# A change to a kernel

A Trainium2 kernel in raw Bass. Each change is traced through the code before it is run; then its result is given, and at the end why.

## The inputs

From the reference program:

~~~python
kernel_name = 'mk_early_fusion_d1_tok_img768_r4_b1e296'
~~~

The reference program's inputs, by name, type and shape:

~~~text
x: float32 [16, 64, 64, 3]
txt: float32 [16, 128, 192]
L0_tok_gamma: float32 [3840]
L0_tok_beta: float32 [3840]
L0_tok_W: float32 [3840, 192]
L0_tok_b: float32 [192]
L0_attn_w_attn: float32 [192, 576]
L0_attn_b_attn: float32 [576]
L0_attn_w_proj: float32 [192, 192]
L0_attn_b_proj: float32 [192]
L0_ffn_router_w: float32 [8, 192]
L0_ffn_w1: float32 [8, 192, 768]
L0_ffn_w2: float32 [8, 768, 192]
~~~

## The kernel

This version passes the check below. Parts that the changes do not touch are left out, as marked.

~~~python
from contextlib import ExitStack
import concourse.bass as bass
from concourse import mybir
F32 = mybir.dt.float32
F16 = mybir.dt.float16
I32 = mybir.dt.int32
U32 = mybir.dt.uint32
ALU = mybir.AluOpType
ACT = mybir.ActivationFunctionType
AX = mybir.AxisListType.X
P = 128
B, TXT, IMG, D = 16, 128, 16, 192
S = TXT + IMG
N = B * S
HEADS, DH = 12, 16
PAIRS = HEADS // 2
STK = 2 * 3 * DH
AUG = STK + 2
E, DFF, TOPK = 8, 768, 2
FC = DFF // P
NT = N // P
SR = 2 * P
REGION = N + SR
SPARE = E * REGION
SLOTS = (N * TOPK - E) // SR + E
ROW = 196
ROW_ID, ROW_GATE = 192, 193
HALO = 18 * 18 * 3
TG = 10
CH, CK = 40, 54 + 48
EPS_TOK, EPS_LN = 1e-3, 1e-5
AREA = 17250
STEPS = B // 2
NBLK = -(-3 * S // 32)
XT_AT = 7
OP_AT = 4
SHIFTS = ((1, 1), (1, 0), (1, 2), (0, 1), (2, 1))
C_ID, C_UP = 0, 128
C_LOQ, C_LOK = 256, 257
C_Z = 258
C_VM = 260
C_DESC = 272
C_ER = 280
C_TID = 288
C_SLOT = C_TID + 2 * NT
C_TRI = C_SLOT + SLOTS + 1
NCONST = C_TRI + E * E
def build_program(nc, halo, txt, tok_w, tok_gb, rows, bvt, bqk, w_attn, w_proj, router, w1, w2, consts, out):
    with ExitStack() as ctx:
        def sb(name, shape, dt):
            return ctx.enter_context(nc.sbuf_tensor(name, shape, dt))
        def sem(name):
            return ctx.enter_context(nc.semaphore(name))
        bank = [ctx.enter_context(nc.psum_tensor(f"bank{i}", [P, 512], F32)) for i in range(8)]
        routed = nc.dram_tensor("routed_rows", [SPARE + SR, ROW], F32, kind="Internal")
        expert_out = nc.dram_tensor("expert_out", [N * TOPK, D], F32, kind="Internal")
# ... lines 57 to 62 left out
        scrap = sb("scrap", [1, 1], F32)
# ... lines 64 to 70 left out
        rw = sb("rw", [P, 4, E], F16)
        w1s = sb("w1s", [P, E, 4, DFF], F16)
        w2s = sb("w2s", [P, E, 2, FC * D], F16)
        h1 = sb("h1", [P, NT, D], F32)
        xt = sb("xt", [P, 3, N], F16)
        stage = sb("stage", [P, 3, 4 * D], F32)
        mv = sb("mv", [P, NT, 2], F32)
        ve = sb("ve", [P, NT], F32)
        rs = sb("rs", [P, NT], F32)
        bst = sb("bst", [P, 2, 10, 6], F32)
        bst_tiles = bst[:].rearrange("p u k s -> p (u k) s")
        xn32 = sb("xn32", [P, 2, D], F32)
        area = sb("area", [P, AREA], F32)
        def cut(cols, at):
            return area[:, at[0] - cols:at[0]]
        def region(cursor, cols):
            cursor[0] += cols
            assert cursor[0] <= AREA, cursor
            return area[:, cursor[0] - cols:cursor[0]]
# ... lines 90 to 93 left out
        XG = 4
# ... lines 95 to 99 left out
        SW = PAIRS * 2 * S
        def stack(cursor):
            return region(cursor, SW // 2)[0:AUG, :].bitcast(F16).rearrange("p (r u t) -> p r u t", r=PAIRS, u=2)
# ... lines 103 to 107 left out
        rowb = region(cc, 4 * ROW).rearrange("p (u k w) -> p u k w", u=2, k=2)
# ... lines 109 to 112 left out
        top = region(cc, 16).rearrange("p (u e) -> p u e", u=2)
# ... lines 114 to 116 left out
        pr = region(cc, 16).rearrange("p (u e) -> p u e", u=2)
        oh = region(cc, 32).rearrange("p (u k e) -> p u k e", u=2, k=2)
        place = region(cc, 16).rearrange("p (u e) -> p u e", u=2)
        hit = region(cc, 32).rearrange("p (u k e) -> p u k e", u=2, k=2)
# ... lines 121 to 127 left out
        pt = [region(aa, HEADS * S).rearrange("p (h t) -> p h t", h=HEADS) for _ in range(2)]
# ... lines 129 to 136 left out
        x2 = region(aa, 2 * 3 * P // 2).bitcast(F16).rearrange("p (u c t) -> p u c t", u=2, c=3)
        a16 = region(aa, 8).bitcast(F16).rearrange("p (u e) -> p u e", u=2)
        pos = region(aa, 4).bitcast(U32).rearrange("p (u k) -> p u k", u=2)
        assert aa[0] <= ta[0], (aa, ta)
        ctab = pt[0].rearrange("p h t -> p (h t)")
        ea = [0]
        xr = [region(ea, 2 * ROW).rearrange("p (h w) -> p h w", h=2) for _ in range(4)]
        xe = [region(ea, 3 * SR // 2).bitcast(F16).rearrange("p (c t) -> p c t", c=3) for _ in range(2)]
        g32 = [region(ea, 2 * SR) for _ in range(3)]
        gh = [region(ea, FC * SR // 2).bitcast(F16) for _ in range(2)]
        gl = [region(ea, FC * SR // 2).bitcast(F16) for _ in range(2)]
        yb = [region(ea, 2 * D).rearrange("p (h d) -> p h d", h=2) for _ in range(4)]
        yk = [region(ea, 2 * D) for _ in range(4)]
        of = [region(ea, D) for _ in range(4)]
        itab = sb("itab", [1, 128], I32)
        (ld_c, ld_halo, ld_tw, ld_row, ld_txt, ld_wa, ld_wp, ld_st, pads_in, slot_in, yk_in, out_st) = [sem(n) for n in (
            "ld_c", "ld_halo", "ld_tw", "ld_row", "ld_txt", "ld_wa", "ld_wp", "ld_st", "pads_in", "slot_in", "yk_in", "out_st")]
        slot_ld = [sem(f"slot_ld{i}") for i in range(4)]
        y_st = [sem(f"y_st{i}") for i in range(4)]
        yk_ld = [sem(f"yk_ld{i}") for i in range(4)]
        ld_txts = [sem(f"ld_txt{i}") for i in range(2)]
        ld_tws = [sem(f"ld_tw{i}") for i in range(4)]
        ld_stage = [sem(f"ld_stage{i}") for i in range(4)]
        names = ("pe_tt pe_tm pe_xt pe_P pe_S pe_A pe_V pe_ST pe_PV pe_OP pe_T pe_R pe_K pe_cnt pe_mT pe_up pe_L2 "
                 "ac_tg ac_hm ac_aux ac_exp ac_sm ac_hl ac_gh ac_g ac_misc ac_xt ac_vt ac_x2 ac_split dv_vb dv_wp pe_bv "
                 "dv_pre dv_var0 dv_patch dv_tg dv_hl0 dv_xt dv_st dv_kz dv_qz dv_S dv_n dv_h dv_var dv_hl dv_x2 dv_l dv_A "
                 "dv_pos dv_tab dv_mT dv_gl dv_y dv_out dv_link "
                 "po_xrep po_rs0 po_rs po_row po_split po_link po_const po_wqk row_st").split()
        sm_ = {n: sem(n) for n in names}
        class Link:
            def __init__(self, eng, semaphore):
                self.eng, self.sem, self.base, self.n = eng, semaphore, 0, 0
            def put(self, ins):
                self.n += 1
                ins.then_inc(self.sem, 1)
                return self.base + self.n
            def __call__(self, ins, alone=False):
                wait(self.eng, self.sem, self.put(ins), alone)
        def wait(eng, name, value, alone=False):
            if isinstance(value, int) and value <= 0:
                return
            if alone and not isinstance(value, int):
                eng.wait_ge(ld_c, 16)
            eng.wait_ge(sm_[name] if isinstance(name, str) else name, value)
        def inc(ins, name, by=1):
            ins.then_inc(sm_[name], by)
        def halo_rows(t, shift, rb):
            dr, dc = SHIFTS[shift]
            at = (2 * rb + dr) * 54 + 3 * dc
            return patch[:, t, at:at + CK]
        def attention(step, eng, tally=None):
            step(eng, 0, 0)
            if tally:
                first = tally.base + tally.n
            with eng.Fori(0, (STEPS - 2) // 2) as j:
                if tally:
                    per = tally.per
                    tally.base, tally.n = j * per + first, 0
                step(eng, j * 2 + 1, 1)
                step(eng, j * 2 + 2, 0)
                if tally:
                    assert tally.n == per, (tally.n, per)
            if tally:
                tally.base, tally.n = first + per * ((STEPS - 2) // 2), 0
            step(eng, STEPS - 1, 1)
        PARTS = ((0, DFF, w1s, 0, 0), (1, DFF, w1s, 2, 0), (2, 4 * D, w2s, 0, 0), (0, 2 * D, w2s, 0, 4 * D))
        block = ctx.enter_context(nc.Block())
        @block.sync
        def _(sp):
# ... lines 206 to 208 left out
            def token_weights(g):
                sp.dma_start(tokw[:, TG * g:TG * g + TG, :], tok_w[:, TG * g:TG * g + TG, :]).then_inc(ld_tws[g], 16)
# ... lines 211 to 240 left out
            sp.wait_ge(sm_["dv_tab"], 1)
            twice = padrow.rearrange("p (o w) -> p o w", o=1).broadcast_to([P, 2, ROW])
            sp.dma_start(routed[SPARE:SPARE + SR, :].rearrange("(p h) w -> p h w", h=2), twice).then_inc(pads_in, 16)
            for e in range(E):
                r = nc.sync.value_load(itab[0:1, 64 + e:65 + e], min_val=0, max_val=SPARE - SR)
                sp.dma_start(routed[bass.ds(r, SR), :].rearrange("(p h) w -> p h w", h=2), twice).then_inc(pads_in, 16)
            sp.wait_ge(pads_in, 16 * (E + 1))
            sp.wait_ge(sm_["row_st"], 16 * 4 * (STEPS + 1))
            def slot(s, p):
                r = nc.sync.value_load(itab[0:1, bass.ds(s, 1)], min_val=0, max_val=SPARE)
                if not isinstance(s, int) or s >= 4:
                    sp.wait_ge(y_st[p], (s - p) * 8)
                sp.dma_start(xr[p], routed[bass.ds(r, SR), :].rearrange("(p h) w -> p h w", h=2)).then_inc(slot_ld[p], 16)
            for s in range(6):
                slot(s, s % 4)
            with sp.Fori(0, (SLOTS - 5) // 4) as j:
                for n in range(4):
                    slot(j * 4 + (6 + n), (6 + n) % 4)
            for p in range(4):
                sp.wait_ge(y_st[p], 32 * len(range(p, SLOTS, 4)))
            ykv = expert_out.rearrange("(t k) d -> t (k d)", k=2)
            with sp.Fori(0, 4) as j:
                for p in range(4):
                    wait(sp, "dv_out", j * 4, alone=True)
                    sp.dma_start(yk[p], ykv[bass.ds(j * 4 * S + (p * S + IMG), P), :]).then_inc(yk_ld[p], 16)
            sp.wait_ge(sm_["dv_out"], 14)
            for i in range(2):
                v = ykv.rearrange("(i b t) w -> i b t w", i=2, t=S)[i, :, 0:IMG, :]
                for b in range(8):
                    sp.dma_start(yk[i][16 * b:16 * b + 16, :], v[b]).then_inc(yk_ld[i], 16)
        @block.tensor
        def _(pe):
            mm = nc.tensor.matmul
            pe.wait_ge(ld_c, 16)
            def transposes(c):
                if c == 0:
                    pe.wait_ge(sm_["dv_patch"], 2)
                wait(pe, "dv_tg" if c % 2 == 0 else "ac_tg", c // 2)
                for t in range(2):
                    last = nc.tensor.transpose(bank[c % 2][0:CK, P * t:P * t + P], halo_rows(t, c // 8, c % 8), ident)
                inc(last, "pe_tt")
# ... lines 282 to 376 left out
            def out_project(i, u, src):
                for j in range(3):
                    last = mm(bank[u][:, 0:D], src(j), wp[:, j, :], start=j == 0, stop=j == 2)
                inc(last, "pe_OP")
            def post_t(i):
                wait(pe, "dv_hl", i + 1)
                wait(pe, "dv_pos", i)
                for u in range(2):
                    o = bank[7][:].bitcast(F16)[:, 3 * P * u:3 * P * u + 3 * P]
                    r = rowb[:, u, 0, 0:D].bitcast(F16)
                    nc.tensor.transpose(o[:, 0:P], r[:, 0:P], id16[:])
                    nc.tensor.transpose(o[:, P:2 * P], r[:, 2 * P:3 * P], id16[:])
                    last = nc.tensor.transpose(o[:, 2 * P:3 * P], r[:, P:2 * P], id16[:])
                inc(last, "pe_T")
            def post_router(i):
                wait(pe, "ac_x2", i + 1)
                for u in range(2):
                    for n, (t, k) in enumerate(((0, 0), (0, 1), (1, 0), (2, 2), (2, 3))):
                        last = mm(bank[7][:, 384 + 8 * u:392 + 8 * u], x2[:, u, t, :], rw[:, k, :], start=n == 0, stop=n == 4)
                inc(last, "pe_R")
            def post_rank(i):
                wait(pe, "dv_A", i + 1)
                for u in range(2):
                    o = bank[7][:, 400 + 8 * u:408 + 8 * u]
                    mm(o, up16[:], a16[:, u, :], start=True, stop=False)
                    if u:
                        mm(o, ones16[:], a16[:, 0, :], start=False, stop=False)
                    last = mm(o, ones16[:], acc16, start=False, stop=True)
                inc(last, "pe_K")
# ... lines 406 to 457 left out
            wait(pe, "dv_h", 2 * STEPS)
            for u in range(2):
                out_project(STEPS, u, lambda j: oti[:, j, u, :])
            for i in (STEPS - 1, STEPS):
                post_t(i)
                post_router(i)
                post_rank(i)
            wait(pe, "dv_pos", STEPS + 1)
            inc(mm(bank[7][0:1, 416:424], ones16[:, 0:1], acc16, start=True, stop=True), "pe_cnt")
            def experts_of(s, n):
                return nc.values_load_multi_w_load_instructions(itab[0:1, bass.ds(s + 72, n)], engines=[nc.tensor.engine],
                                                                min_val=0, max_val=E - 1)[1]
# ... lines 470 to 519 left out
        def _(act):
# ... lines 521 to 524 left out
            def to_xt(i):
                for u in range(2):
                    wait(act, "pe_xt", 2 * i + u + 1)
                    src = bank[4 + 2 * (i % 2) + u][:].bitcast(F16)[:, 0:3 * P].rearrange("p (c t) -> p c t", c=3)
                    inc(actf(xt[:, :, (2 * i + u) * S:(2 * i + u) * S + TXT], src, ACT.Copy), "ac_xt")
# ... lines 530 to 546 left out
            def low_half(i, chunks):
                for c in chunks:
                    wait(act, "pe_P", i * 12 + (c + 1))
                    wait(act, "dv_st", i * 12 + (c - 1))
                    inc(actf(hm[c % 2], bank[c % 2][0:STK, 0:2 * S], ACT.Identity, bias=bqlo[:, c:c + 1],
                             scale=cst[0:STK, C_LOQ + c // PAIRS:C_LOQ + c // PAIRS + 1]), "ac_hm")
            def aux(i, par, u):
                wait(act, "pe_A", i * 2 + u + 1)
                for k in range(2):
                    last = actf(qs[par][STK:AUG, 3 * k:3 * k + 3, u, :], bank[4 + k][STK:AUG, 0:3 * S].rearrange("p (r t) -> p r t", r=3), ACT.Copy)
                inc(last, "ac_aux")
# ... lines 558 to 568 left out
            def value_rows(i):
                wait(act, "pe_V", i * 2 + 1)
                wait(act, "pe_PV", i * 2)
                inc(actf(vts[:, :, 0:DH], bank[2][:, 0:2 * D].rearrange("p (h d) -> p h d", h=2 * HEADS), ACT.Copy), "ac_vt")
            def post_x2(i):
                wait(act, "pe_T", i + 1)
                inc(actf(x2.rearrange("p u c t -> p (u c t)"), bank[7][:].bitcast(F16)[:, 0:6 * P], ACT.Copy), "ac_x2")
            def post_exp(i):
                wait(act, "dv_l", i + 1)
                inc(actf(pr, lg, ACT.Exp), "ac_sm")
            def split_high(e, n):
                slot_, size, dst, k, at = PARTS[n]
                wait(act, ld_stage[n], e * (32 if n == 1 else 16) + (32 if n == 1 else 16))
                hi = dst[:, bass.ds(e, 1), k, at:at + size].rearrange("p a f -> p (a f)")
                inc(actf(hi, stage[:, slot_, 0:size], ACT.Copy), "ac_split")
# ... lines 584 to 609 left out
                    post_exp(i - 1)
            attention(step, act)
            split_high(STEPS - 1, 3)
            for i in (STEPS - 1, STEPS):
                post_x2(i)
                post_exp(i)
            nc.scalar.preload_act_table(ACT.Gelu_apprx_tanh)
            def gelus(s, q):
                for b in range(3):
                    wait(act, "pe_up", s * 3 + (b + 1))
                    if b == 0:
                        wait(act, "pe_L2", s - 1)
                    wait(act, "dv_gl", s * 3 + (b - 2))
                    src = bank[3 * q + b][:, 0:2 * SR]
                    actf(gh[q][:, 2 * SR * b:2 * SR * b + 2 * SR], src, ACT.Gelu_apprx_tanh)
                    inc(actf(g32[b], src, ACT.Gelu_apprx_tanh), "ac_g")
            for s in range(5):
                gelus(s, s % 2)
            with act.Fori(0, (SLOTS - 5) // 4) as j:
                for n in range(4):
                    gelus(j * 4 + (5 + n), (5 + n) % 2)
            with act.Fori(0, 4) as j:
                for p in range(4):
                    wait(act, "dv_out", j * 4 + (p + 1))
                    act.dma_start(out.rearrange("b t d -> (b t) d")[bass.ds(j * 4 * S + (p * S + IMG), P), :], of[p]).then_inc(out_st, 16)
            for i in range(2):
                wait(act, "dv_out", 16 + i + 1)
                for b in range(8):
                    act.dma_start(out[8 * i + b, 0:IMG, :], of[i][16 * b:16 * b + 16, :]).then_inc(out_st, 16)
            act.wait_ge(out_st, 16 * (16 + 16))
        @block.vector
        def _(dve):
            v = nc.vector
# ... lines 643 to 663 left out
            def tile_stats(t):
                return v.bn_stats(bst_tiles[:, t, :], h1[:, t, :])
            def tile_variances(tiles):
                for t in tiles:
                    last = v.bn_aggr(mv[:, t, :], bst_tiles[:, t, :])
                link(last)
                a, b = tiles[0], tiles[-1] + 1
                inc(v.tensor_scalar(ve[:, a:b], mv[:, a:b, 1], EPS_LN, None, ALU.add), "dv_var0")
# ... lines 672 to 712 left out
                last = v.tensor_copy(xt[:, c, :].rearrange("p (b t) -> p b t", b=B)[:, 0:8, TXT:S], src)
            inc(last, "dv_xt")
            wait(dve, "po_const", 2)
            def norm_stats(tiles, n):
                for u in range(n):
                    last = v.bn_stats(bst[:, u, 0, :], tiles(u))
                link(last)
                v.memset(scrap[:], 0.0)
                for u in range(n):
                    last = v.bn_aggr(mv[:, u, :], bst[:, u, 0, :])
                link(last)
                return v.tensor_scalar(ve[:, 0:n], mv[:, 0:n, 1], EPS_LN, None, ALU.add)
            def stacks(i, par, chunks):
                for c in chunks:
                    wait(dve, "ac_hm", i * 12 + (c + 1))
                    dst = (qs, ks)[c // PAIRS][par][0:STK, c % PAIRS, :, :].rearrange("p u t -> p (u t)")
                    inc(v.scalar_tensor_tensor(dst, bank[c % 2][0:STK, 0:2 * S], bq[:, c:c + 1], hm[c % 2], ALU.add, ALU.subtract), "dv_st")
            def separate(which, i, par, u):
                src, dst, name = (ks, kz, "dv_kz") if which == "k" else (qs, qz, "dv_qz")
                if which == "q":
                    wait(dve, "ac_aux", i * 2 + u + 1)
                else:
                    wait(dve, "dv_st", i * 12 + 12)
                    wait(dve, "pe_ST", i * 14 + 7 * u - 7 if u else i * 14 - 7)
                for h in range(2):
                    last = v.tensor_scalar(dst[u][:, h, :, :], src[par][:, :, u, :], cst[0:AUG, C_Z + h:C_Z + h + 1], None, ALU.mult)
                if which == "k":
                    for h in range(2):
                        last = v.tensor_scalar(kzi[u][:, :, h, :], ks[par][:, :, u, TXT:S], cst[0:AUG, C_Z + h:C_Z + h + 1], None, ALU.mult)
                inc(last, name)
# ... lines 743 to 761 left out
            def normalise(i, u, part, before):
                if 1 <= part <= 3:
                    wait(dve, "dv_link", before)
                if part == 0:
                    wait(dve, "pe_PV", i * 2 + u + 1)
                    last = v.transpose(rden, bank[6][:, 0:32 * NBLK])
                elif part == 1:
                    last = v.reciprocal(rec, rden.rearrange("p (k b) -> p k b", b=32)[:, :, DH:DH + 1].rearrange("p k o -> p (k o)"))
                elif part == 2:
                    last = v.transpose(rden, rec.rearrange("p (k o) -> p k o", o=1).broadcast_to([P, NBLK, 32]))
                elif part == 3:
                    wait(dve, "pe_OP", i * 2 + (u - 1))
                    inc(v.tensor_tensor(ot[u].rearrange("p j t -> p (j t)"), bank[6][:, 0:3 * S], rden[:, 0:3 * S], ALU.mult), "dv_n")
                    return
                else:
                    wait(dve, "dv_n", i * 2 + u + 1)
                    dst = oti.rearrange("p j i (b t) -> p j (i b) t", b=8)[:, :, bass.ds(i * 2 + u, 1), :].rearrange("p j b t -> p j (b t)")
                    last = v.tensor_copy(dst, ot[u][:, :, TXT:S])
                return link.put(last)
            def residual(i, u):
                wait(dve, "pe_OP", i * 2 + u + 1)
                t = h1[:, bass.ds(i * 2 + u, 1), :].rearrange("p a d -> p (a d)")
                inc(v.tensor_tensor(t, bank[u][:, 0:D], t, ALU.add), "dv_h")
            def post_stats(i):
                wait(dve, "dv_h", i * 2 + 2, alone=True)
                inc(norm_stats(lambda u: h1[:, bass.ds(i * 2 + u, 1), :].rearrange("p a d -> p (a d)"), 2), "dv_var")
            def post_rows(i):
                wait(dve, "po_rs", i + 1)
                for u in range(2):
                    t = h1[:, bass.ds(i * 2 + u, 1), :].rearrange("p a d -> p (a d)")
                    last = v.tensor_scalar(xn32[:, u, :], t, mv[:, u, 0:1], rs[:, u:u + 1], ALU.subtract, ALU.mult)
                link(last)
                dve.wait_ge(sm_["row_st"], i * 64) if not (isinstance(i, int) and i == 0) else None
                link(v.tensor_copy(rowb[:, :, 0, 0:D].bitcast(F16)[:, :, 0:D], xn32[:]))
                r = rowb[:, :, 0, 0:D].bitcast(F16)
                v.tensor_tensor(r[:, :, D:2 * P], xn32[:, :, P:D], r[:, :, P:D], ALU.subtract)
                inc(v.tensor_tensor(r[:, :, 2 * P:3 * P], xn32[:, :, 0:P], r[:, :, 0:P], ALU.subtract), "dv_hl")
            def const8(c, shape):
                ap = cst[:, c:c + E]
                return (ap.rearrange("p (o e) -> p o e", o=1) if len(shape) == 3 else ap.rearrange("p (o q e) -> p o q e", o=1, q=1)).broadcast_to(shape)
            def route(i, part, before):
                if part:
                    wait(dve, "dv_link", before)
                l = bank[7][:, 384:400].rearrange("p (u e) -> p u e", u=2)
                if part == 0:
                    wait(dve, "pe_R", i + 1)
                if part < 2:
                    v.memset(scrap[:], 0.0)
                if part == 0:
                    for u in range(2):
                        last = v.max(top[:, u, :], l[:, u, :])
                elif part == 1:
                    for u in range(2):
                        last = v.max_index(topi[:, u, :], top[:, u, :], l[:, u, :])
                elif part == 2:
                    inc(v.tensor_tensor(lg, top, top[:, :, 0:1].broadcast_to([P, 2, E]), ALU.subtract), "dv_l")
                    last = v.tensor_copy(topf, topi[:, :, 0:2])
                elif part == 3:
                    last = v.tensor_tensor(oh, const8(C_SLOT, [P, 2, 2, E]),
                                           topf.rearrange("p u (k o) -> p u k o", o=1).broadcast_to([P, 2, 2, E]), ALU.is_equal)
                elif part == 4:
                    last = v.tensor_tensor(a16, oh[:, :, 0, :], oh[:, :, 1, :], ALU.add)
                    inc(v.memset(scrap[:], 0.0), "dv_A")
                elif part == 5:
                    wait(dve, "ac_sm", i + 1)
                    last = v.tensor_reduce(den, pr, AX, ALU.add)
                elif part == 6:
                    last = v.reciprocal(den, den)
                else:
                    wait(dve, "po_row", i + 1)
                    last = v.tensor_tensor(rowb[:, :, :, ROW_GATE:ROW_GATE + 1].rearrange("p u k o -> p u (k o)"), pr[:, :, 0:2],
                                           den.rearrange("p (u o) -> p u o", o=1).broadcast_to([P, 2, 2]), ALU.mult)
                return link.put(last)
            def post_pos(i):
                wait(dve, "pe_K", i + 1)
                link(v.tensor_tensor(place, bank[7][:, 400:416].rearrange("p (u e) -> p u e", u=2), const8(C_ER, [P, 2, E]), ALU.add))
                v.tensor_tensor(acc16, acc16, a16[:, 0, :], ALU.add)
                link(v.tensor_tensor(hit, oh, place.rearrange("p u (o e) -> p u o e", o=1).broadcast_to([P, 2, 2, E]), ALU.mult))
                v.tensor_tensor(acc16, acc16, a16[:, 1, :], ALU.add)
                with nc.allow_low_precision(reason="one term of each sum is not zero, a whole number"):
                    inc(v.tensor_reduce(pos, hit, AX, ALU.add), "dv_pos")
            stacks(0, 0, range(12))
            separate("k", 0, 0, 0)
            separate("k", 0, 0, 1)
# ... lines 846 to 893 left out
                    post_pos(i - 1)
            link.per = 44
            attention(step, dve, link)
            def post(i):
                at = None
                for part in range(8):
                    at = route(i, part, at)
                post_pos(i)
            at = None
            for part in range(5):
                at = normalise(STEPS - 1, 1, part, at)
            wait(dve, "dv_link", at)
            residual(STEPS - 1, 1)
            post_stats(STEPS - 1)
            post_rows(STEPS - 1)
            residual(STEPS, 0)
            residual(STEPS, 1)
            post(STEPS - 1)
            post_stats(STEPS)
            post_rows(STEPS)
            post(STEPS)
            wait(dve, "pe_cnt", 1)
            wait(dve, "dv_pos", STEPS + 1)
            cnt, til, cum, fl = ctab[0:1, 0:8], ctab[0:1, 8:16], ctab[0:1, 16:24], ctab[0:1, 24:32]
# ... lines 918 to 926 left out
            NS = SLOTS + 1
# ... lines 928 to 942 left out
            def low_g(s, q, b):
                wait(dve, "ac_g", s * 3 + (b + 1))
                at = slice(2 * SR * b, 2 * SR * b + 2 * SR)
                inc(v.tensor_tensor(gl[q][:, at], g32[b], gh[q][:, at], ALU.subtract), "dv_gl")
            def slot_x(s, q):
                wait(dve, "pe_mT", s + 1)
                wait(dve, "pe_up", s * 3 - 3)
                inc(v.tensor_copy(xe[q].rearrange("p c t -> p (c t)"), bank[6][:].bitcast(F16)[:, 0:3 * SR]), "dv_mT")
            def slot_y(s, p):
                wait(dve, "pe_L2", s + 1)
                if not isinstance(s, int) or s >= 4:
                    dve.wait_ge(y_st[p], (s - p) * 8)
                for h in range(2):
                    last = v.tensor_scalar(yb[p][:, h, :], bank[7][:, D * h:D * h + D], xr[p][:, h, ROW_GATE:ROW_GATE + 1], None, ALU.mult)
                inc(last, "dv_y")
            def slot_step(s, p):
                low_g(s, p % 2, 0)
                slot_x(s + 1, (p + 1) % 2)
                low_g(s, p % 2, 1)
                low_g(s, p % 2, 2)
                if not isinstance(s, int) or s:
                    slot_y(s - 1, (p - 1) % 4)
# ... lines 965 to 968 left out
                for n in range(4):
                    slot_step(j * 4 + (5 + n), (5 + n) % 4)
            slot_y(SLOTS - 1, (SLOTS - 1) % 4)
            def finish(t, p, uses):
                dve.wait_ge(yk_ld[p], uses)
                res = h1[:, bass.ds(t, 1), :].rearrange("p a d -> p (a d)")
                link(v.tensor_tensor(yk[p][:, 0:D], yk[p][:, 0:D], yk[p][:, D:2 * D], ALU.add))
                inc(v.tensor_tensor(of[p], res, yk[p][:, 0:D], ALU.add), "dv_out")
            n0 = link.base + link.n
            with dve.Fori(0, 4) as j:
                link.base, link.n = j * 4 + n0, 0
                for p in range(4):
                    if p == 0:
                        dve.wait_ge(out_st, j * 64)
                    finish(j * 4 + p, p, j * 16 + 16)
            link.base, link.n = n0 + 16, 0
            dve.wait_ge(out_st, 16 * 16)
            for i in range(2):
                finish(16 + i, i, 4 * 16 + 8 * 16)
        @block.gpsimd
        def _(pool):
            g = nc.gpsimd
            link = Link(pool, sm_["po_link"])
            link(g.memset(nhalf[:], -0.5))
            def powers(a, b):
                return g.tensor_tensor(rs[:, a:b], ve[:, a:b], nhalf[:, 0:b - a], ALU.pow)
# ... lines 995 to 1034 left out
            def image_rows(i):
                wait(pool, "pe_V", i * 2, alone=True)
                for u in range(2):
                    for c in range(3):
                        src = xt[:, c:c + 1, bass.ds((i * 2 + u) * S + TXT, IMG)].broadcast_to([P, 8, IMG])
                        last = g.tensor_copy(xrep[u][:, c, :].rearrange("p (b t) -> p b t", b=8), src)
                inc(last, "po_xrep")
            def rows_twice(i):
                wait(pool, "dv_hl", i + 1, alone=True)
                for k in range(2):
                    src = cst[:, C_TID:C_TID + 2 * NT].rearrange("p (t k) -> p t k", k=2)[:, bass.ds(i * 2, 2), k:k + 1]
                    g.tensor_copy(rowb[:, :, k, ROW_ID:ROW_ID + 1].bitcast(I32), src)
                inc(g.tensor_copy(rowb[:, :, 1, 0:D], rowb[:, :, 0, 0:D]), "po_row")
            def scatter(i):
                wait(pool, "dv_pos", i + 1, alone=True)
                for u in range(2):
                    for k in range(2):
                        g.indirect_dma_start(routed[:, :], bass.IndirectOffsetOnAxis(ap=pos[:, u, k:k + 1], axis=0),
                                             rowb[:, u, k, :], None).then_inc(sm_["row_st"], 16)
            def split_low(e, n):
                slot_, size, dst, k, at = PARTS[n]
                wait(pool, "ac_split", e * 4 + (n + 1), alone=True)
                hi = dst[:, bass.ds(e, 1), k, at:at + size].rearrange("p a f -> p (a f)")
                lo = dst[:, bass.ds(e, 1), k + 1, at:at + size].rearrange("p a f -> p (a f)")
                inc(g.tensor_tensor(lo, stage[:, slot_, 0:size], hi, ALU.subtract), "po_split")
# ... lines 1060 to 1070 left out
                    image_rows(i + 1)
            image_rows(0)
            attention(step, pool)
            for i in (STEPS - 1, STEPS):
                wait(pool, "dv_var", i + 1, alone=True)
                inc(powers(0, 2), "po_rs")
                rows_twice(i)
                if i == STEPS - 1:
                    split_low(i, 3)
                scatter(i)
            bound = g.to_reg(N * TOPK - 1)
            def put(s, p):
                wait(pool, "dv_y", s + 1 if isinstance(s, int) else g.to_reg(s + 1), alone=True)
                for h in range(2):
                    g.indirect_dma_start(expert_out[:, :], bass.IndirectOffsetOnAxis(ap=xr[p][:, h, ROW_ID:ROW_ID + 1].bitcast(U32), axis=0),
                                         yb[p][:, h, :], None, bounds_check=bound, oob_is_err=False).then_inc(y_st[p], 16)
# ... lines 1087 to 1097 left out
    part = (r[:STK] // DH) % 3
# ... lines 1099 to 1114 left out
def kernel(x, txt, L0_tok_gamma, L0_tok_beta, L0_tok_W, L0_tok_b, L0_attn_w_attn, L0_attn_b_attn, L0_attn_w_proj,
# ... lines 1116 to 1122 left out
    def by_shift(a):
        a = np.asarray(a).reshape(8, 2, 16, 5, 3, -1)
        a = a.transpose(1, 2, 4, 3, 0, 5).reshape(2, 48, CH, -1)
        return np.pad(a, ((0, 0), (0, 6), (0, 0), (0, 0))).reshape(108, CH, -1)[:CK]
    ba = np.asarray(L0_attn_b_attn)
    bqk = np.tile(ba[:2 * D].reshape(2 * PAIRS, 2, 1, DH), (1, 1, 3, 1)).reshape(2 * PAIRS, STK).T
# ... lines 1129 to 1150 left out
    args = [nc.dram_tensor(k, a.shape, mybir.dt.from_np(a.dtype), kind="ExternalInput").ap() for k, a in arrays.items()]
    out = nc.dram_tensor("out", (B, S, D), F32, kind="ExternalOutput").ap()
# ... lines 1153 to 1156 left out
~~~

## The check

Each version is built for the chip and then run in the instruction-level simulator with its race detector on. The run must end, and the outputs must be finite and agree with the reference within bounds. A version can fail by a data race, a semaphore race, a deadlock, NaN or inf, wrong values, a read of memory that it has not written, or a refusal by the build. The simulator fills memory that was never written with NaN and refuses most reads of bytes that still belong to an earlier tile.

## Change 1, to the kernel above

~~~diff
--- before.py
+++ after.py
@@ -138,6 +138,7 @@
         a16 = region(aa, 8).bitcast(F16).rearrange("p (u e) -> p u e", u=2)
         pos = region(aa, 4).bitcast(U32).rearrange("p (u k) -> p u k", u=2)
         assert aa[0] <= ta[0], (aa, ta)
+        rowb_last = pt[1].rearrange("p h t -> p (h t)")[:, 0:4 * ROW].rearrange("p (u k w) -> p u k w", u=2, k=2)
         ctab = pt[0].rearrange("p h t -> p (h t)")
         ea = [0]
         xr = [region(ea, 2 * ROW).rearrange("p (h w) -> p h w", h=2) for _ in range(4)]
@@ -146,14 +147,15 @@
         gh = [region(ea, FC * SR // 2).bitcast(F16) for _ in range(2)]
         gl = [region(ea, FC * SR // 2).bitcast(F16) for _ in range(2)]
         yb = [region(ea, 2 * D).rearrange("p (h d) -> p h d", h=2) for _ in range(4)]
-        yk = [region(ea, 2 * D) for _ in range(4)]
-        of = [region(ea, D) for _ in range(4)]
+        fa = [0]
+        yk = [region(fa, 4 * D).rearrange("p (t k d) -> p t k d", t=2, k=2) for _ in range(NT // 2)]
+        of = [region(fa, 2 * D).rearrange("p (t d) -> p t d", t=2) for _ in range(NT // 2)]
         itab = sb("itab", [1, 128], I32)
         (ld_c, ld_halo, ld_tw, ld_row, ld_txt, ld_wa, ld_wp, ld_st, pads_in, slot_in, yk_in, out_st) = [sem(n) for n in (
             "ld_c", "ld_halo", "ld_tw", "ld_row", "ld_txt", "ld_wa", "ld_wp", "ld_st", "pads_in", "slot_in", "yk_in", "out_st")]
         slot_ld = [sem(f"slot_ld{i}") for i in range(4)]
         y_st = [sem(f"y_st{i}") for i in range(4)]
-        yk_ld = [sem(f"yk_ld{i}") for i in range(4)]
+        yk_ld = [sem(f"yk_ld{i}") for i in range(NT // 2)]
         ld_txts = [sem(f"ld_txt{i}") for i in range(2)]
         ld_tws = [sem(f"ld_tw{i}") for i in range(4)]
         ld_stage = [sem(f"ld_stage{i}") for i in range(4)]
@@ -161,7 +163,7 @@
                  "ac_tg ac_hm ac_aux ac_exp ac_sm ac_hl ac_gh ac_g ac_misc ac_xt ac_vt ac_x2 ac_split dv_vb dv_wp pe_bv "
                  "dv_pre dv_var0 dv_patch dv_tg dv_hl0 dv_xt dv_st dv_kz dv_qz dv_S dv_n dv_h dv_var dv_hl dv_x2 dv_l dv_A "
                  "dv_pos dv_tab dv_mT dv_gl dv_y dv_out dv_link "
-                 "po_xrep po_rs0 po_rs po_row po_split po_link po_const po_wqk row_st").split()
+                 "po_xrep po_rs0 po_rs po_row po_split po_link po_const po_zero po_wqk row_st").split()
         sm_ = {n: sem(n) for n in names}
         class Link:
             def __init__(self, eng, semaphore):
@@ -241,33 +243,29 @@
             sp.wait_ge(sm_["dv_tab"], 1)
             twice = padrow.rearrange("p (o w) -> p o w", o=1).broadcast_to([P, 2, ROW])
             sp.dma_start(routed[SPARE:SPARE + SR, :].rearrange("(p h) w -> p h w", h=2), twice).then_inc(pads_in, 16)
-            for e in range(E):
-                r = nc.sync.value_load(itab[0:1, 64 + e:65 + e], min_val=0, max_val=SPARE - SR)
+            def table(at, n, top):
+                return nc.values_load_multi_w_load_instructions(itab[0:1, at:at + n], engines=[nc.sync.engine], min_val=0, max_val=top)[1]
+            for r in table(64, E, SPARE - SR):
                 sp.dma_start(routed[bass.ds(r, SR), :].rearrange("(p h) w -> p h w", h=2), twice).then_inc(pads_in, 16)
             sp.wait_ge(pads_in, 16 * (E + 1))
             sp.wait_ge(sm_["row_st"], 16 * 4 * (STEPS + 1))
-            def slot(s, p):
-                r = nc.sync.value_load(itab[0:1, bass.ds(s, 1)], min_val=0, max_val=SPARE)
+            def slot(s, p, r):
                 if not isinstance(s, int) or s >= 4:
                     sp.wait_ge(y_st[p], (s - p) * 8)
                 sp.dma_start(xr[p], routed[bass.ds(r, SR), :].rearrange("(p h) w -> p h w", h=2)).then_inc(slot_ld[p], 16)
-            for s in range(6):
-                slot(s, s % 4)
+            for s, r in enumerate(table(0, 6, SPARE)):
+                slot(s, s % 4, r)
             with sp.Fori(0, (SLOTS - 5) // 4) as j:
                 for n in range(4):
-                    slot(j * 4 + (6 + n), (6 + n) % 4)
+                    s = j * 4 + (6 + n)
+                    slot(s, (6 + n) % 4, nc.sync.value_load(itab[0:1, bass.ds(s, 1)], min_val=0, max_val=SPARE))
             for p in range(4):
                 sp.wait_ge(y_st[p], 32 * len(range(p, SLOTS, 4)))
-            ykv = expert_out.rearrange("(t k) d -> t (k d)", k=2)
-            with sp.Fori(0, 4) as j:
-                for p in range(4):
-                    wait(sp, "dv_out", j * 4, alone=True)
-                    sp.dma_start(yk[p], ykv[bass.ds(j * 4 * S + (p * S + IMG), P), :]).then_inc(yk_ld[p], 16)
-            sp.wait_ge(sm_["dv_out"], 14)
-            for i in range(2):
-                v = ykv.rearrange("(i b t) w -> i b t w", i=2, t=S)[i, :, 0:IMG, :]
-                for b in range(8):
-                    sp.dma_start(yk[i][16 * b:16 * b + 16, :], v[b]).then_inc(yk_ld[i], 16)
+            ykv = expert_out.rearrange("(b t k) d -> b t (k d)", b=B, k=2)
+            for u in range(2):
+                sp.dma_start(yk[0][:, u, :, :].rearrange("p k d -> p (k d)"), ykv[8 * u:8 * u + 8, 0:IMG, :]).then_inc(yk_ld[0], 16)
+            for i in range(B // 2):
+                sp.dma_start(yk[1 + i].rearrange("p t k d -> p t (k d)"), ykv[2 * i:2 * i + 2, IMG:S, :].rearrange("b t w -> t b w")).then_inc(yk_ld[1 + i], 16)
         @block.tensor
         def _(pe):
             mm = nc.tensor.matmul
@@ -378,26 +376,28 @@
                 for j in range(3):
                     last = mm(bank[u][:, 0:D], src(j), wp[:, j, :], start=j == 0, stop=j == 2)
                 inc(last, "pe_OP")
-            def post_t(i):
+            def post_t(i, rows=rowb, b=7):
                 wait(pe, "dv_hl", i + 1)
-                wait(pe, "dv_pos", i)
+                if b == 7:
+                    wait(pe, "dv_pos", i)
                 for u in range(2):
-                    o = bank[7][:].bitcast(F16)[:, 3 * P * u:3 * P * u + 3 * P]
-                    r = rowb[:, u, 0, 0:D].bitcast(F16)
+                    o = bank[b][:].bitcast(F16)[:, 3 * P * u:3 * P * u + 3 * P]
+                    r = rows[:, u, 0, 0:D].bitcast(F16)
                     nc.tensor.transpose(o[:, 0:P], r[:, 0:P], id16[:])
                     nc.tensor.transpose(o[:, P:2 * P], r[:, 2 * P:3 * P], id16[:])
                     last = nc.tensor.transpose(o[:, 2 * P:3 * P], r[:, P:2 * P], id16[:])
                 inc(last, "pe_T")
-            def post_router(i):
+            def post_router(i, b=7):
                 wait(pe, "ac_x2", i + 1)
                 for u in range(2):
                     for n, (t, k) in enumerate(((0, 0), (0, 1), (1, 0), (2, 2), (2, 3))):
-                        last = mm(bank[7][:, 384 + 8 * u:392 + 8 * u], x2[:, u, t, :], rw[:, k, :], start=n == 0, stop=n == 4)
+                        last = mm(bank[b][:, 384 + 8 * u:392 + 8 * u], x2[:, u, t, :], rw[:, k, :], start=n == 0, stop=n == 4)
                 inc(last, "pe_R")
-            def post_rank(i):
+            def post_rank(i, b=7):
                 wait(pe, "dv_A", i + 1)
+                wait(pe, "dv_pos", i)
                 for u in range(2):
-                    o = bank[7][:, 400 + 8 * u:408 + 8 * u]
+                    o = bank[b][:, 400 + 8 * u:408 + 8 * u]
                     mm(o, up16[:], a16[:, u, :], start=True, stop=False)
                     if u:
                         mm(o, ones16[:], a16[:, 0, :], start=False, stop=False)
@@ -458,10 +458,12 @@
             wait(pe, "dv_h", 2 * STEPS)
             for u in range(2):
                 out_project(STEPS, u, lambda j: oti[:, j, u, :])
-            for i in (STEPS - 1, STEPS):
-                post_t(i)
-                post_router(i)
-                post_rank(i)
+            post_t(STEPS - 1)
+            post_router(STEPS - 1)
+            post_t(STEPS, rowb_last, 6)
+            post_rank(STEPS - 1)
+            post_router(STEPS, 6)
+            post_rank(STEPS, 6)
             wait(pe, "dv_pos", STEPS + 1)
             inc(mm(bank[7][0:1, 416:424], ones16[:, 0:1], acc16, start=True, stop=True), "pe_cnt")
             def experts_of(s, n):
@@ -570,9 +572,9 @@
                 wait(act, "pe_V", i * 2 + 1)
                 wait(act, "pe_PV", i * 2)
                 inc(actf(vts[:, :, 0:DH], bank[2][:, 0:2 * D].rearrange("p (h d) -> p h d", h=2 * HEADS), ACT.Copy), "ac_vt")
-            def post_x2(i):
+            def post_x2(i, b=7):
                 wait(act, "pe_T", i + 1)
-                inc(actf(x2.rearrange("p u c t -> p (u c t)"), bank[7][:].bitcast(F16)[:, 0:6 * P], ACT.Copy), "ac_x2")
+                inc(actf(x2.rearrange("p u c t -> p (u c t)"), bank[b][:].bitcast(F16)[:, 0:6 * P], ACT.Copy), "ac_x2")
             def post_exp(i):
                 wait(act, "dv_l", i + 1)
                 inc(actf(pr, lg, ACT.Exp), "ac_sm")
@@ -610,8 +612,8 @@
                     post_exp(i - 1)
             attention(step, act)
             split_high(STEPS - 1, 3)
-            for i in (STEPS - 1, STEPS):
-                post_x2(i)
+            for i, b in ((STEPS - 1, 7), (STEPS, 6)):
+                post_x2(i, b)
                 post_exp(i)
             nc.scalar.preload_act_table(ACT.Gelu_apprx_tanh)
             def gelus(s, q):
@@ -628,15 +630,13 @@
             with act.Fori(0, (SLOTS - 5) // 4) as j:
                 for n in range(4):
                     gelus(j * 4 + (5 + n), (5 + n) % 2)
-            with act.Fori(0, 4) as j:
-                for p in range(4):
-                    wait(act, "dv_out", j * 4 + (p + 1))
-                    act.dma_start(out.rearrange("b t d -> (b t) d")[bass.ds(j * 4 * S + (p * S + IMG), P), :], of[p]).then_inc(out_st, 16)
-            for i in range(2):
-                wait(act, "dv_out", 16 + i + 1)
-                for b in range(8):
-                    act.dma_start(out[8 * i + b, 0:IMG, :], of[i][16 * b:16 * b + 16, :]).then_inc(out_st, 16)
-            act.wait_ge(out_st, 16 * (16 + 16))
+            wait(act, "dv_out", 1)
+            for u in range(2):
+                act.dma_start(out[8 * u:8 * u + 8, 0:IMG, :], of[0][:, u, :]).then_inc(out_st, 16)
+            for i in range(B // 2):
+                wait(act, "dv_out", 2 + i)
+                act.dma_start(out[2 * i:2 * i + 2, IMG:S, :].rearrange("b t d -> t b d"), of[1 + i]).then_inc(out_st, 16)
+            act.wait_ge(out_st, 16 * (2 + B // 2))
         @block.vector
         def _(dve):
             v = nc.vector
@@ -713,15 +713,6 @@
                 last = v.tensor_copy(xt[:, c, :].rearrange("p (b t) -> p b t", b=B)[:, 0:8, TXT:S], src)
             inc(last, "dv_xt")
             wait(dve, "po_const", 2)
-            def norm_stats(tiles, n):
-                for u in range(n):
-                    last = v.bn_stats(bst[:, u, 0, :], tiles(u))
-                link(last)
-                v.memset(scrap[:], 0.0)
-                for u in range(n):
-                    last = v.bn_aggr(mv[:, u, :], bst[:, u, 0, :])
-                link(last)
-                return v.tensor_scalar(ve[:, 0:n], mv[:, 0:n, 1], EPS_LN, None, ALU.add)
             def stacks(i, par, chunks):
                 for c in chunks:
                     wait(dve, "ac_hm", i * 12 + (c + 1))
@@ -782,27 +773,35 @@
                 wait(dve, "pe_OP", i * 2 + u + 1)
                 t = h1[:, bass.ds(i * 2 + u, 1), :].rearrange("p a d -> p (a d)")
                 inc(v.tensor_tensor(t, bank[u][:, 0:D], t, ALU.add), "dv_h")
-            def post_stats(i):
+            def post_stats(i, k=0):
                 wait(dve, "dv_h", i * 2 + 2, alone=True)
-                inc(norm_stats(lambda u: h1[:, bass.ds(i * 2 + u, 1), :].rearrange("p a d -> p (a d)"), 2), "dv_var")
-            def post_rows(i):
+                for u in range(2):
+                    last = v.bn_stats(bst[:, u, 0, :], h1[:, bass.ds(i * 2 + u, 1), :].rearrange("p a d -> p (a d)"))
+                link(last)
+                v.memset(scrap[:], 0.0)
+                for u in range(2):
+                    last = v.bn_aggr(mv[:, k + u, :], bst[:, u, 0, :])
+                link(last)
+                inc(v.tensor_scalar(ve[:, k:k + 2], mv[:, k:k + 2, 1], EPS_LN, None, ALU.add), "dv_var")
+            def post_rows(i, rows=rowb, k=0):
                 wait(dve, "po_rs", i + 1)
                 for u in range(2):
                     t = h1[:, bass.ds(i * 2 + u, 1), :].rearrange("p a d -> p (a d)")
-                    last = v.tensor_scalar(xn32[:, u, :], t, mv[:, u, 0:1], rs[:, u:u + 1], ALU.subtract, ALU.mult)
+                    last = v.tensor_scalar(xn32[:, u, :], t, mv[:, k + u, 0:1], rs[:, k + u:k + u + 1], ALU.subtract, ALU.mult)
                 link(last)
-                dve.wait_ge(sm_["row_st"], i * 64) if not (isinstance(i, int) and i == 0) else None
-                link(v.tensor_copy(rowb[:, :, 0, 0:D].bitcast(F16)[:, :, 0:D], xn32[:]))
-                r = rowb[:, :, 0, 0:D].bitcast(F16)
+                if k == 0 and not (isinstance(i, int) and i == 0):
+                    dve.wait_ge(sm_["row_st"], i * 64)
+                r = rows[:, :, 0, 0:D].bitcast(F16)
+                link(v.tensor_copy(r[:, :, 0:D], xn32[:]))
                 v.tensor_tensor(r[:, :, D:2 * P], xn32[:, :, P:D], r[:, :, P:D], ALU.subtract)
                 inc(v.tensor_tensor(r[:, :, 2 * P:3 * P], xn32[:, :, 0:P], r[:, :, 0:P], ALU.subtract), "dv_hl")
             def const8(c, shape):
                 ap = cst[:, c:c + E]
                 return (ap.rearrange("p (o e) -> p o e", o=1) if len(shape) == 3 else ap.rearrange("p (o q e) -> p o q e", o=1, q=1)).broadcast_to(shape)
-            def route(i, part, before):
+            def route(i, part, before, b=7, rows=rowb):
                 if part:
                     wait(dve, "dv_link", before)
-                l = bank[7][:, 384:400].rearrange("p (u e) -> p u e", u=2)
+                l = bank[b][:, 384:400].rearrange("p (u e) -> p u e", u=2)
                 if part == 0:
                     wait(dve, "pe_R", i + 1)
                 if part < 2:
@@ -829,12 +828,12 @@
                     last = v.reciprocal(den, den)
                 else:
                     wait(dve, "po_row", i + 1)
-                    last = v.tensor_tensor(rowb[:, :, :, ROW_GATE:ROW_GATE + 1].rearrange("p u k o -> p u (k o)"), pr[:, :, 0:2],
+                    last = v.tensor_tensor(rows[:, :, :, ROW_GATE:ROW_GATE + 1].rearrange("p u k o -> p u (k o)"), pr[:, :, 0:2],
                                            den.rearrange("p (u o) -> p u o", o=1).broadcast_to([P, 2, 2]), ALU.mult)
                 return link.put(last)
-            def post_pos(i):
+            def post_pos(i, b=7):
                 wait(dve, "pe_K", i + 1)
-                link(v.tensor_tensor(place, bank[7][:, 400:416].rearrange("p (u e) -> p u e", u=2), const8(C_ER, [P, 2, E]), ALU.add))
+                link(v.tensor_tensor(place, bank[b][:, 400:416].rearrange("p (u e) -> p u e", u=2), const8(C_ER, [P, 2, E]), ALU.add))
                 v.tensor_tensor(acc16, acc16, a16[:, 0, :], ALU.add)
                 link(v.tensor_tensor(hit, oh, place.rearrange("p u (o e) -> p u o e", o=1).broadcast_to([P, 2, 2, E]), ALU.mult))
                 v.tensor_tensor(acc16, acc16, a16[:, 1, :], ALU.add)
@@ -894,24 +893,26 @@
                     post_pos(i - 1)
             link.per = 44
             attention(step, dve, link)
-            def post(i):
+            def post(i, b, rows):
                 at = None
                 for part in range(8):
-                    at = route(i, part, at)
-                post_pos(i)
+                    at = route(i, part, at, b, rows)
+                post_pos(i, b)
             at = None
             for part in range(5):
                 at = normalise(STEPS - 1, 1, part, at)
             wait(dve, "dv_link", at)
             residual(STEPS - 1, 1)
             post_stats(STEPS - 1)
-            post_rows(STEPS - 1)
             residual(STEPS, 0)
             residual(STEPS, 1)
-            post(STEPS - 1)
-            post_stats(STEPS)
-            post_rows(STEPS)
-            post(STEPS)
+            post_stats(STEPS, 2)
+            post_rows(STEPS - 1)
+            wait(dve, "dv_hl", STEPS)
+            wait(dve, "po_zero", 1)
+            post_rows(STEPS, rowb_last, 2)
+            post(STEPS - 1, 7, rowb)
+            post(STEPS, 6, rowb_last)
             wait(dve, "pe_cnt", 1)
             wait(dve, "dv_pos", STEPS + 1)
             cnt, til, cum, fl = ctab[0:1, 0:8], ctab[0:1, 8:16], ctab[0:1, 16:24], ctab[0:1, 24:32]
@@ -969,22 +970,17 @@
                 for n in range(4):
                     slot_step(j * 4 + (5 + n), (5 + n) % 4)
             slot_y(SLOTS - 1, (SLOTS - 1) % 4)
-            def finish(t, p, uses):
-                dve.wait_ge(yk_ld[p], uses)
-                res = h1[:, bass.ds(t, 1), :].rearrange("p a d -> p (a d)")
-                link(v.tensor_tensor(yk[p][:, 0:D], yk[p][:, 0:D], yk[p][:, D:2 * D], ALU.add))
-                inc(v.tensor_tensor(of[p], res, yk[p][:, 0:D], ALU.add), "dv_out")
-            n0 = link.base + link.n
-            with dve.Fori(0, 4) as j:
-                link.base, link.n = j * 4 + n0, 0
-                for p in range(4):
-                    if p == 0:
-                        dve.wait_ge(out_st, j * 64)
-                    finish(j * 4 + p, p, j * 16 + 16)
-            link.base, link.n = n0 + 16, 0
-            dve.wait_ge(out_st, 16 * 16)
-            for i in range(2):
-                finish(16 + i, i, 4 * 16 + 8 * 16)
+            def finish(g):
+                t = B if g == 0 else 2 * g - 2
+                wait(dve, "dv_link", sums[g])
+                inc(v.tensor_tensor(of[g], h1[:, t:t + 2, :], yk[g][:, :, 0, :], ALU.add), "dv_out")
+            sums = []
+            for g in range(NT // 2):
+                dve.wait_ge(yk_ld[g], 32 if g == 0 else 16)
+                sums.append(link.put(v.tensor_tensor(yk[g][:, :, 0, :], yk[g][:, :, 0, :], yk[g][:, :, 1, :], ALU.add)))
+                if g:
+                    finish(g - 1)
+            finish(NT // 2 - 1)
         @block.gpsimd
         def _(pool):
             g = nc.gpsimd
@@ -1039,18 +1035,18 @@
                         src = xt[:, c:c + 1, bass.ds((i * 2 + u) * S + TXT, IMG)].broadcast_to([P, 8, IMG])
                         last = g.tensor_copy(xrep[u][:, c, :].rearrange("p (b t) -> p b t", b=8), src)
                 inc(last, "po_xrep")
-            def rows_twice(i):
+            def rows_twice(i, rows=rowb):
                 wait(pool, "dv_hl", i + 1, alone=True)
                 for k in range(2):
                     src = cst[:, C_TID:C_TID + 2 * NT].rearrange("p (t k) -> p t k", k=2)[:, bass.ds(i * 2, 2), k:k + 1]
-                    g.tensor_copy(rowb[:, :, k, ROW_ID:ROW_ID + 1].bitcast(I32), src)
-                inc(g.tensor_copy(rowb[:, :, 1, 0:D], rowb[:, :, 0, 0:D]), "po_row")
-            def scatter(i):
+                    g.tensor_copy(rows[:, :, k, ROW_ID:ROW_ID + 1].bitcast(I32), src)
+                inc(g.tensor_copy(rows[:, :, 1, 0:D], rows[:, :, 0, 0:D]), "po_row")
+            def scatter(i, rows=rowb):
                 wait(pool, "dv_pos", i + 1, alone=True)
                 for u in range(2):
                     for k in range(2):
                         g.indirect_dma_start(routed[:, :], bass.IndirectOffsetOnAxis(ap=pos[:, u, k:k + 1], axis=0),
-                                             rowb[:, u, k, :], None).then_inc(sm_["row_st"], 16)
+                                             rows[:, u, k, :], None).then_inc(sm_["row_st"], 16)
             def split_low(e, n):
                 slot_, size, dst, k, at = PARTS[n]
                 wait(pool, "ac_split", e * 4 + (n + 1), alone=True)
@@ -1071,13 +1067,17 @@
                     image_rows(i + 1)
             image_rows(0)
             attention(step, pool)
-            for i in (STEPS - 1, STEPS):
-                wait(pool, "dv_var", i + 1, alone=True)
-                inc(powers(0, 2), "po_rs")
-                rows_twice(i)
-                if i == STEPS - 1:
-                    split_low(i, 3)
-                scatter(i)
+            wait(pool, "pe_PV", 2 * STEPS, alone=True)
+            inc(g.memset(rowb_last.rearrange("p u k w -> p (u k w)"), 0.0), "po_zero")
+            wait(pool, "dv_var", STEPS, alone=True)
+            inc(powers(0, 2), "po_rs")
+            wait(pool, "dv_var", STEPS + 1, alone=True)
+            inc(powers(2, 4), "po_rs")
+            rows_twice(STEPS - 1)
+            rows_twice(STEPS, rowb_last)
+            scatter(STEPS - 1)
+            scatter(STEPS, rowb_last)
+            split_low(STEPS - 1, 3)
             bound = g.to_reg(N * TOPK - 1)
             def put(s, p):
                 wait(pool, "dv_y", s + 1 if isinstance(s, int) else g.to_reg(s + 1), alone=True)
~~~

### Trace

1. Hunks in order.
- Views: `rowb_last` = 784 columns of `pt[1]`; `yk` (9 of 768 columns) and `of` (9 of 384) from a new cursor `fa`; `yk_ld` 4 to 9; new semaphore `po_zero`.
- sync: table loads by `table`, `slot` takes r, output gathers as 2 + 8 DMAs.
- tensor: `post_t`, `post_router`, `post_rank` take a bank; the tail is interleaved, bank 6 for i=8.
- scalar: `post_x2` takes a bank; 2 + 8 output DMAs.
- vector: `post_stats`, `post_rows`, `route`, `post_pos` take column, rows or bank; the tail is reordered; `finish` is rewritten.
- gpsimd: memset of `rowb_last`; both `powers`, both `rows_twice`, then both `scatter`, then `split_low`.

2. Constants: N=2304, STEPS=8, NT=18. `pt[1]` has 12·144=1728 columns and `rowb_last` needs 4·196=784. `fa` ends at 9·768+9·384=10368, below AREA 17250. The new semaphores number 5+1. `mv`, `ve`, `rs` have 18 columns, so columns 2:4 exist.

3. Is `rowb_last` wholly written and free of `pt[1]`'s old readers? Pool waits `pe_PV` 16, the last PV group, before the memset. DVE waits `po_zero` 1 before `post_rows(STEPS, rowb_last, 2)`. The memset covers columns 194 and 195, which no later instruction writes. `rows_twice(8)` writes the ids and the second copy; route part 7 writes the gates after `po_row` 9; scatter(8) waits `dv_pos` 9. These bytes are in order.

4. Statistics. `post_stats(7)` ends its `bn_aggr` with `link(last)`, so `bst` may be overwritten by `post_stats(8, 2)`. `dv_var` goes 8, 9; Pool raises `po_rs` to 8, then 9; `post_rows(7)` waits 8 and `post_rows(8)` waits 9. `xn32` is rewritten only after `wait(dve, "dv_hl", STEPS)`, met by the last subtraction of `post_rows(7)`. Each `post_stats` holds two links, as `norm_stats` did, so `link.per = 44` is undisturbed by this rewrite.

5. Could the tail deadlock? PE `out_project(8)` needs `dv_h` 16, from `residual(7,1)`. DVE then needs `pe_OP` 17 and 18. Pool gets `dv_var` 9 before `post_rows(7)` needs `po_rs` 8. PE needs `dv_hl` 9 before `post_rank(7)`; DVE issues both `post_rows` before `post(7)`. `route(7,7)` needs `po_row` 8 and `route(8,7)` needs 9; both copies precede the scatters on Pool. `post_pos(7)` needs `pe_K` 8, and PE has by then got past `post_t(8)`. No cycle appears.

6. PSUM. `post_t(8)` writes bank 6 after `dv_hl` 9; DVE's bank 6 reads in `normalise(7,1)` are earlier and linked. `post_router(8)` waits `ac_x2` 9, so ACT has finished reading bank 6. `post_rank(8)` waits `dv_A` 9, after the logits are read. `post_rank(7)` in bank 7 waits `dv_A` 8. The groups in each bank open one after another, so a cleared `has_written` bit costs nothing. No bank collision follows.

7. Is `x2` overwritten early? `post_x2(8)` waits `pe_T` 9; PE issues `post_router(7)` before `post_t(8)`, and the Trainium skill's tensor engine page says MATMULs start and complete in program order. `acc16`: `post_rank(8)` waits `dv_pos` 8, after both adds of `post_pos(7)`. `a16`: `route(8,4)` follows `wait(dve, "pe_K", 8)`. `lg`: `route(8,2)` follows the `ac_sm` 8 wait. `pr`: `post_exp(8)` waits `dv_l` 9, after `route(7,7)`.

8. A removed wait: for i=8, `dve.wait_ge(sm_["row_st"], i * 64)` now runs only when `k == 0`. Before, DVE stopped at `row_st` 512 before `post_rows(8)`, hence before `post_pos(8)`. That covered `rowb`, which is now separate. What else do the scatters read? `bass.IndirectOffsetOnAxis(ap=pos[:, u, k:k + 1], axis=0)`: the offsets in `pos`, which has one copy, `region(aa, 4)`, with u and k dimensions but none for the step.

9. Values for `pos`. In a middle trip, say i=4, `post_rows(4)` waits `row_st` 256, so the offsets of scatters 0 to 3 have been consumed before `post_pos(4)` writes. For i=7, `post_rows(7, k=0)` waits 448, protecting scatter(6). DVE then runs `post_pos(7)`, `dv_pos` becomes 8, and Pool may begin the four indirect DMAs of `scatter(STEPS - 1)`. DVE goes straight to `post(STEPS, 6, rowb_last)` and its `post_pos(8)`, whose `v.tensor_reduce(pos, hit, AX, ALU.add)` rewrites all four columns.

10. Does another wait close this? DVE's waits between the two writes are `pe_R` 9, `ac_sm` 9, `po_row` 9, `pe_K` 9 and its own links. `po_row` 9 comes from `rows_twice(STEPS, rowb_last)`, which stands before `scatter(STEPS - 1)` on Pool. PE's `post_rank(8)` waits `dv_A` 9 and `dv_pos` 8, both from DVE. ACT waits only `pe_T` and `dv_l` here. After `rows_twice(8)` Pool raises `row_st` by its DMAs and `po_split` by `split_low`; neither is awaited by anything leading to `post_pos(8)`. Thus the read of `pos` by scatter(7) and the write by `post_pos(8)` are unordered. The Trainium skill's DMA page has Q7 code generate such descriptors and names the completion semaphore as a DMA's ordering; `dv_pos` 8 only opens the reads and says nothing of their end. If the write won, rows of step 7 would go to step 8's places.

11. `split_low` after the scatters: it waits only on `ac_split` 32, and ACT runs `split_high(STEPS - 1, 3)` ahead of its tail. The consumer's wait on the low half is left out.

12. Output. The gathers start after all `y_st` totals, so `xr`, `yb` and the expert buffers under `yk` are finished with. `yk[1+i]` is [128,2,384] against t, b, w; `finish(g)` uses tile 2g-2 and tile 16 for g=0, which agrees. `dv_out` is 1 for g=0 and 2+i afterwards; `out_st` reaches 16·10. Every sum is awaited by `wait(dve, "dv_link", sums[g])`. The image DMAs pair a [128,384] SBUF side with an [8,16,384] DRAM side: the element counts agree at 49152 and the partition is dim 0, but whether the builder accepts unequal ranks is not settled by the printed lines.

13. `table(64, E, ...)` and `table(0, 6, ...)` read `itab` after `dv_tab` 1, with the column ranges of the old loads. The ids run in the same order, so the row addresses are unchanged.

14. Ranking. The unordered pair on `pos` exists on every schedule, because no semaphore links the scatter to the later reduce. The DMA shape question is only a possibility. Wrong values would be a consequence of the same overlap and would come after the race report. The forecast is a data race on `pos` between scatter(STEPS-1) and `post_pos(STEPS)`.

Verdict before the run: it fails with a data race (chance of passing: 14 in 100).

### Result

The version failed with a data race.

~~~text
RaceCondition: Single-core race (core 0)
WRITE(area) without proper synchronization with prior op READ(area) that updates row_st to 464, but this WRITE only waited on row_st >= 448.
Prior Instruction I-7989 :  PL DMACopy out=[dt.float32@routed_rows_set:[[196, 20736], [1, 196]]] in=[dt.float32@area_set+15148:[[17250, 128], [1, 196]], dt.uint32@area_set+13442:[[17250, 128], [1, 1]], R[Pool_last_index_7987]] queue=qPoolDynamic mode=Copy oob_is_err=True cce_op=AluOpType.bypass single_packet=False ant_dge_precooked=False  update:S[row_st]+=16
Current Instruction I-7247 : DVE TensorReduce out=[dt.uint32@area_set+13442:[[17250, 128], [1, 4]]] in=[dt.float32@area_set+17208:[[17250, 128], [8, 4], [1, 8]]] op=AluOpType.add axis=AxisListType.X  update:S[dv_pos]++1
~~~

## Trying a fix

Steps 8 to 10 found it. I-7989 is the first DMA of `scatter(STEPS - 1)`: its semaphore update takes `row_st` to 464, or 448 + 16, and it reads `pos` at column 13442. I-7247 is the reduce in `post_pos(STEPS)`, ordered only past 448.

~~~diff
--- before.py
+++ after.py
@@ -898,4 +898,5 @@
                 for part in range(8):
                     at = route(i, part, at, b, rows)
+                dve.wait_ge(sm_["row_st"], i * 64)
                 post_pos(i, b)
             at = None
~~~

For i = 8 the wait is 512, the sum of all scatters through step 7, so all four readers of `pos` are done before the reduce. Those DMAs need only `dv_pos` 8, already raised, and `scatter(STEPS, rowb_last)` needs `dv_pos` 9, so no cycle arises and nothing else can fill the count. For i = 7 the wait repeats 448. The remaining risk is a fault later in the rewritten output tail that the race hid. Chance of passing: 83 in 100.

The patched version passed the check.

The pass confirms that ordering the reduce after scatter 7 clears the race, and that the tail behind it has no fault the check finds; the patched version was not run on a chip. It cures the fault. It gives up the overlap of scatter 7's offset reads with `post_pos(STEPS)`, whose `place` and `hit` steps now wait as well, though the wait could stand just before the reduce. A second copy of `pos` was another place to mend.

## Why change 1 failed

The deciding rule is in the message, and the Trainium skill's overview page agrees: engines meet only through semaphores, and unsynchronised access to the same memory is a real hazard. In the original kernel, the wait in `post_rows(STEPS)` for `row_st` 8·64 = 512 protected the offsets as well as `rowb`. A chip could send step 7's rows to wrong places; not run.

The trace in hindsight. The forecast was right. Steps 8 to 10 decided it and hold, except that the old wait for `row_st` 512 stood inside `post_rows(8)`, before its first write of `rowb`, and not before the call. The open doubt of step 12, whether the builder takes a [128,384] side against an [8,16,384] side, is settled: the patched version keeps those DMAs and passes. Step 11 rested in part on a left-out line, the consumer's wait on the low half; the patched version keeps that order of `split_low` as well. The trace named no second fault, and the run of the patched version showed none.

To carry over. When a wait is dropped because one buffer got a second copy, list every operand of the instructions whose completion it awaited, the offset tensor of an indirect DMA included, and check that each one whose bytes a later instruction touches, with a write on either side, has its own copy or is ordered in another way.
